# A change to a kernel

A Trainium2 kernel in raw Bass. Each change is traced through the code before it is run; then its result is given, and at the end why.

## The inputs

From the reference program:

~~~python
kernel_name = 'mk_sandwich_d1_jaxref_r8_d1d55c'
~~~

The reference program's inputs, by name, type and shape:

~~~text
L0_attn_x: float32 [4, 1024, 128]
L0_attn_W_dq: float32 [128, 32]
L0_attn_W_uq: float32 [32, 128]
L0_attn_W_dkv: float32 [128, 32]
L0_attn_W_uk: float32 [32, 128]
L0_attn_W_uv: float32 [32, 128]
L0_attn_W_o: float32 [128, 128]
L0_ffn_wqkv: float32 [2, 128, 1536]
L0_ffn_q_scale: float32 [2, 64]
L0_ffn_k_scale: float32 [2, 64]
L0_ffn_wo: float32 [2, 512, 128]
L0_ffn_ln_g: float32 [2, 128]
L0_ffn_ln_b: float32 [2, 128]
L0_ffn_w1: float32 [2, 128, 682]
L0_ffn_b1: float32 [2, 682]
L0_ffn_w2: float32 [2, 341, 128]
L0_ffn_b2: float32 [2, 128]
~~~

## The kernel

This version passes the check below. Parts that the changes do not touch are left out, as marked.

~~~python
from contextlib import ExitStack
import numpy as np
import concourse.bass as bass
from concourse import mybir
F32 = mybir.dt.float32
BF16 = mybir.dt.bfloat16
ALU = mybir.AluOpType
ACT = mybir.ActivationFunctionType
AX = mybir.AxisListType
B, S, D = 4, 1024, 128
P = 128
NT = B * S // P
TB = S // P
NCH = NT // 4
# ... lines 15 to 27 left out
DEPTH, HEADS, DH, WIN = 2, 8, 64, 64
INNER = HEADS * DH
QK_SCALE = 8.0
# ... lines 31 to 34 left out
def ge(eng, sem, count):
    if isinstance(count, int) and count <= 0:
# ... lines 37 to 46 left out
def project(nc, io, sb):
    with ExitStack() as ctx:
        def tile(name, shape, dt=F32):
            return ctx.enter_context(nc.sbuf_tensor(name, shape, dt))
        def sem(name):
            return ctx.enter_context(nc.semaphore(name))
# ... lines 53 to 65 left out
        psQK = ctx.enter_context(nc.psum_tensor("p_psQK", [P, 2, 512], F32))
# ... lines 67 to 72 left out
        qk_done, v_done, v_copied = sem("qk_done"), sem("v_done"), sem("v_copied")
# ... lines 74 to 79 left out
        def _(sp):
# ... lines 81 to 83 left out
            sp.dma_start(sb["x"][:, 8:NT, :], x_v[:, 8:NT, :]).then_inc(x_in[2], 16)
# ... lines 85 to 106 left out
        def _(act):
# ... lines 108 to 123 left out
            def high(c, par):
# ... lines 125 to 127 left out
                for w in range(2):
                    if c == 0:
                        act.wait_ge(w_copied, 3)
                    act.wait_ge(qk_done, 2 * c + w + 1)
                    act.activation(parts[:, place, w, 0, :], psQK[:, w, :], ACT.Copy).then_inc(hi_done, 1)
            def copy_v(c, par):
                act.wait_ge(v_done, c + 1)
                if isinstance(c, int) and c == 0:
                    act.wait_ge(ones_set, 3)
                for g in range(NG):
                    src = psV[:, :].rearrange("p (t g j d) -> p g t j d", t=4, g=NG, j=HG)[:, g]
                    dst = sb["v_all"][:, g, bass.ts(c, 4), :].rearrange("p t (j a) -> p t j a", a=VA)[:, :, :, 0:DK]
                    i = act.activation(dst, src, ACT.Copy)
                i.then_inc(v_copied, 1)
            act.wait_ge(down_turned, 1)
            act.activation(w_downT[:, :], psC[0:2 * DC, 0:P], ACT.Copy).then_inc(down_copied, 1)
            pipelined(act, NCH, 2, [(2, copy_xnT), (3, high), (1, normal), (3, copy_v)])
        @block.gpsimd
        def _(pool):
            pool.memset(sb["mhalf"], -0.5).then_inc(ones_set, 1)
            pool.memset(sb["eps"], EPS).then_inc(ones_set, 1)
            def powers(c, par):
                pool.wait_ge(mean_done, c + 1)
                at_least(pool, xn_done, 0, c, -1)
                pool.tensor_tensor(ve[:, par, :], mv[:, par, :, 1], sb["eps"][:, 0:4], ALU.add).then_inc(var_done, 1)
# ... lines 153 to 155 left out
            pipelined(pool, NCH, 2, [(0, powers)])
        @block.vector
        def _(dve):
            dve.memset(sb["v_flat"], 1.0).then_inc(ones_set, 1)
            def mean(c, par):
                if isinstance(c, int) and c < 3:
# ... lines 162 to 177 left out
            def cut(c, par, w):
                place = c % PARTS
                dve.wait_ge(hi_done, 2 * c + w + 1)
                dve.tensor_tensor(rem[:, par, w, :], psQK[:, w, :], parts[:, place, w, 0, :], ALU.subtract).then_inc(rem1_done, 1)
# ... lines 182 to 185 left out
            def copy_weights():
                dve.wait_ge(w_done, 1)
                for w in range(2):
                    dve.tensor_copy(w_heads[:, w, :].rearrange("p (g d j) -> p g d j", g=NG, j=HG),
                                    psQK[:, w, 0:D].rearrange("p (g j d) -> p g d j", g=NG, j=HG)).then_inc(w_copied, 1)
                dve.tensor_copy(w_heads[:, 2, :], psQK[:, 1, D:2 * D]).then_inc(w_copied, 1)
            def cut_q(c, par):
                if isinstance(c, int) and c == 0:
# ... lines 194 to 197 left out
            pipelined(dve, NCH, 2, [(3, cut_q), (1, shifts), (0, mean), (3, cut_k)])
        @block.tensor
        def _(pe):
# ... lines 201 to 203 left out
            pe.matmul(psQK[:, 0, 0:D], w_downT[0:DC, :], sb["w_uq"][0:DC, :], start=True, stop=True)
            pe.matmul(psQK[:, 1, 0:2 * D], w_downT[DC:2 * DC, :], sb["w_ukv"][DC:2 * DC, :], start=True, stop=True).then_inc(w_done, 1)
# ... lines 206 to 211 left out
            def heads(c, par):
                if isinstance(c, int) and c == 0:
                    pe.wait_ge(w_copied, 3)
                at_least(pe, xnT_copied, 0, c, 1)
                for w in range(2):
                    if not isinstance(c, int) or c > 0:
                        pe.wait_ge(rem1_done, 2 * c + w - 1)
                    pe.matmul(psQK[:, w, :], w_heads[:, w, :], xnT[:, par, :], start=True, stop=True).then_inc(qk_done, 1)
                if not isinstance(c, int) or c > 0:
# ... lines 221 to 224 left out
            pipelined(pe, NCH, 2, [(2, transposes), (3, heads)])
# ... lines 226 to 234 left out
def max_group(u):
    G = -1
# ... lines 237 to 248 left out
def nm_slot(s, half):
    G = nm_turn_group(s, half)
    before = sum(1 for s2 in range(NSTAGE) for h2 in range(2) if nm_turn_group(s2, h2) < G)
    return (G + 1) * HG + before
def max_slot(u):
    G = max_group(u)
    return u + sum(1 for e in range(NSTAGE) for qc in range(2) if o_turn_group(e, qc) < G)
def o_slot(e, qc):
    G = o_turn_group(e, qc)
# ... lines 258 to 260 left out
def attend(nc, io, sb):
    with ExitStack() as ctx:
        def tile(name, shape, dt=F32):
            return ctx.enter_context(nc.sbuf_tensor(name, shape, dt))
        def sem(name):
            return ctx.enter_context(nc.semaphore(name))
        NPROB, NRING, MRING = 5, 3, 4
# ... lines 268 to 275 left out
        psM = ctx.enter_context(nc.psum_tensor("a_psM", [P, MRING, 512], F32))
# ... lines 277 to 309 left out
        def _(pe):
# ... lines 311 to 330 left out
            def values(G):
                e, (qc, kt) = G // NGR, EXP_GROUPS[G % NGR]
                q0 = max(0, kt * P - 512 * qc)
                pe.wait_ge(e_read, exp_slot(G, HG - 1) + 1)
                if kt >= 4 * qc:
                    pe.wait_ge(masked, masks_until(G))
                if kt == 0:
                    ge(pe, o_copied, 2 * e + qc)
                col = ((e % NG) * NT + (e // NG) * TB + kt) * HG * VA
                for j in range(HG):
                    mm = pe.matmul(psO[32 * j:32 * j + 32, q0:512], v_flat[:, col + j * VA:col + j * VA + 32],
                                   prob[G % NPROB][:, j, 0:512 - q0], start=(kt == 0), stop=(kt == 4 * qc + 3),
                                   skip_group_check=True)
                mm.then_inc(av_done, 1)
# ... lines 345 to 363 left out
            for G in GROUPS:
# ... lines 365 to 377 left out
                if G % 2:
                    for behind in (AV_LAG + 1, AV_LAG):
                        if G >= behind:
                            values(G - behind)
            for G in GROUPS[-AV_LAG:]:
                values(G)
            turn_outputs(NSTAGE - 1, 1)
        @block.scalar
        def _(act):
            def exps(G, heads):
                qc, kt = EXP_GROUPS[G % NGR]
                w = 512 * (qc + 1) - max(512 * qc, kt * P)
                ge(act, av_done, G - NPROB + 1)
                for j in heads:
                    r = exp_slot(G, j)
                    act.wait_ge(e_ready, r + 1)
                    act.activation(prob[G % NPROB][:, j, 0:w], psE[:, r % NRING, 0:w], ACT.Exp, scale=SCALE0).then_inc(e_read, 1)
# ... lines 395 to 405 left out
            for G in GROUPS:
                e, n = G // NGR, G % NGR
                exps(G, range(2))
# ... lines 409 to 412 left out
                exps(G, range(2, HG))
# ... lines 414 to 419 left out
        def _(pool):
# ... lines 421 to 424 left out
            def cut_maxima(s, half):
                step = (2 * s + half) * 3
                tiles = slice(4 * half, 4 * half + 4)
                whole = nm[:, s % 2, 0, tiles, :].rearrange("p i j -> p (i j)")
# ... lines 429 to 435 left out
                pool.tensor_copy(part[0], whole).then_inc(nm_step, 1)
                pool.wait_ge(nm_step, step + 1)
                pool.tensor_tensor(nmr[:, half, :], whole, part[0], ALU.subtract).then_inc(nm_step, 1)
# ... lines 439 to 454 left out
        def _(dve):
            dve.wait_ge(sb["const_in"], 64)
            def maximum(u):
# ... lines 458 to 463 left out
                scores, low = psM[:, r % MRING, 0:n], nm[:, s % 2, kc, i, j:j + 1]
                if kc == i // 4:
                    dve.tensor_tensor_reduce(scores, scores, sb["mask_q"][:, 512 - n:512], -1.0, -3.0 * NEG, ALU.add, ALU.min, low).then_inc(m_read, 1)
                else:
                    dve.tensor_reduce(low, scores, AX.X, ALU.max, negate=True).then_inc(m_read, 1)
# ... lines 469 to 491 left out
def pipelined(eng, n, ring, steps):
    deepest = max(lag for lag, _ in steps)
    def slot(s, place, whole):
        for lag, fn in steps:
            if whole or 0 <= s - lag < n:
                fn(s - lag, (place - lag) % ring)
    for s in range(n + deepest):
        slot(s, s % ring, False)
def at_least(eng, sem, base, t, k):
    if isinstance(t, int) and t + k <= 0:
        return
    eng.wait_ge(sem, base + t + k)
WINDOW_LOADS = 16 * (4 + 4 * DEPTH)
def load_window_weights(sp, io, sb):
    loads = [(sb["cos"], io["c_cos"]), (sb["sin"], io["c_sin"]), (sb["mask_w"], io["c_mask_w"]), (sb["carry"], io["c_carry"])]
    for l in range(DEPTH):
        loads += [(sb["wqkv"][:, l * 3 * INNER:(l + 1) * 3 * INNER], io["wqkv"][l]),
                  (sb["wo"][:, l * 4 * D:(l + 1) * 4 * D].rearrange("p (c n) -> p c n", n=D), io["wo"][l].rearrange("(c p) n -> p c n", p=P))]
        loads += [(sb["scales"][:, l, w, :], io[name][l:l + 1, :].broadcast_to((P, DH))) for w, name in ((0, "q_scale"), (1, "k_scale"))]
# ... lines 511 to 528 left out
def mix(nc, io, sb):
    with ExitStack() as ctx:
        def tile(name, shape, dt=F32):
            return ctx.enter_context(nc.sbuf_tensor(name, shape, dt))
        def sem(name):
            return ctx.enter_context(nc.semaphore("m_" + name))
# ... lines 535 to 556 left out
        def _(pe):
# ... lines 558 to 570 left out
            pipelined(pe, NCH, 4, [(1, turn), (1, project_out)])
        @block.scalar
        def _(act):
# ... lines 574 to 587 left out
            pipelined(act, NCH, 4, [(1, copy), (3, normal_a), (5, layers_input)])
        @block.gpsimd
        def _(pool):
            def powers(w):
                def fn(c, p):
                    at_least(pool, mean_done[w], 0, c, 1)
                    at_least(pool, (an_done, xf_done)[w], 0, c, -3)
                    pool.tensor_tensor(ve[:, w, p, :], mv[:, w, p, :, 1], sb["eps"][:, 0:4], ALU.add).then_inc(var_done[w], 1)
# ... lines 596 to 598 left out
            pipelined(pool, NCH, 4, [(3, powers(1)), (1, powers(0))])
        @block.vector
        def _(dve):
# ... lines 602 to 622 left out
            def residual(c, r):
                p = r % 2
                at_least(dve, an_done, 0, c, 1)
                x = sb["x"][:, bass.ts(c, 4), :]
                dve.tensor_tensor(x, x, an[:, p, :, :], ALU.add).then_inc(x1_done, 1)
                at_least(dve, x1_done, 0, c, 1)
                moments(1, c, r, lambda t: sb["x"][:, c * 4 + t, :])
            pipelined(dve, NCH, 4, [(1, moments_a), (3, residual), (4, shifts_x), (2, shifts_a)])
def window(nc, io, sb, layer):
    base = layer * NT
    with ExitStack() as ctx:
        def tile(name, shape, dt=F32):
            return ctx.enter_context(nc.sbuf_tensor(f"{name}{layer}", shape, dt))
        def sem(name):
            return sb["kept"]("w_" + name)
        wqkv, wo = sb["wqkv"], sb["wo"]
        cos, sin = tile("w_cos", [P, TB, 2, DH]), tile("w_sin", [P, TB, 2, DH])
        hT = tile("w_hT", [P, 2, P + 1])
# ... lines 641 to 647 stand in the diff
        vb = [tile(f"w_vb{r}_", [P, INNER]) for r in range(4)]
        bias = tile("w_bias", [P, 2, HEADS])
        den, rden = tile("w_den", [P, 2, HEADS]), tile("w_rden", [P, 2, HEADS])
        prob = tile("w_prob", [P, 2, 2, 4, P])
        pT = tile("w_pT", [P, 2, 4, P])
        oT = tile("w_oT", [P, 4, P])
        psQK = ctx.enter_context(nc.psum_tensor(f"w_psQK_{layer}", [P, 2, 512], F32))
        psV = ctx.enter_context(nc.psum_tensor(f"w_psV_{layer}", [P, 512], F32))
        psT = ctx.enter_context(nc.psum_tensor(f"w_psT_{layer}", [P, 2, 512], F32))
        psS = ctx.enter_context(nc.psum_tensor(f"w_psS_{layer}", [P, 2, 512], F32))
        psO = ctx.enter_context(nc.psum_tensor(f"w_psO_{layer}", [P, 512], F32))
        w_in, tables, zeroed = sb["w_in"], sem("tables"), sem("zeroed")
        vb_in = [sem(f"vb_in{r}") for r in range(4)]
        xT_done, hT_copied, carried = sem("xT_done"), sem("hT_copied"), sem("carried")
        qk_done, v_done, sq_done, ss_done, ssm_done, rn_done = (sem(x) for x in ("qk_done", "v_done", "sq_done", "ss_done", "ssm_done", "rn_done"))
        v_copied, raw_done, t1_done, t2_done, rot_done, unit_done = (sem(x) for x in ("v_copied", "raw_done", "t1_done", "t2_done", "rot_done", "unit_done"))
        qkT_done, qT_copied, kT_copied = sem("qkT_done"), sem("qT_copied"), sem("kT_copied")
        s_done, bias_done, exp_done = sem("s_done"), sem("bias_done"), sem("exp_done")
        rden_done, prob_done = sem("rden_done"), sem("prob_done")
        pT_done, pT_copied = [sem("pT_done0"), sem("pT_done1")], [sem("pT_copied0"), sem("pT_copied1")]
        av_done, oT_copied, y_done, xf_done = sem("av_done"), sem("oT_copied"), sem("y_done"), sem("xf_done")
        block = ctx.enter_context(nc.Block())
        def halves(eng, s, t, k):
            if isinstance(t, int) and 2 * t + k <= 0:
# ... lines 672 to 679 stand in the diff
                at_least(sp, v_copied, base, t, 1)
                halves(sp, av_done, t, -4)
                sp.dma_start(vb[r][WIN:P, :], v[r][0:WIN, :]).then_inc(vb_in[r], 16)
                sp.dma_start(vb[(r + 1) % 4][0:WIN, :], v[r][WIN:P, :]).then_inc(vb_in[r], 16)
            sp.wait_ge(zeroed, layer * 4 + 4)
            for t in range(NT):
                if t == 8:
                    load_mlp_weights(nc, sp, io, sb, layer)
                spread_v(t, t % 4)
        @block.tensor
        def _(pe):
            def turn_x(t, r):
                at_least(pe, pT_copied[0], base, t, -4)
                at_least(pe, hT_copied, base, t, 0)
                pe.transpose(psT[:, 0, 0:P], sb["xf"][:, t, :], sb["ident"]).then_inc(xT_done, 1)
            def project_qk(t, r, w):
                if w == 0:
# ... lines 697 to 702 stand in the diff
                pe.matmul(psV[:, :], hT[:, r % 2, 0:P], wqkv[:, bass.ds(layer * (3 * INNER) + 2 * INNER, INNER)], start=True, stop=True).then_inc(v_done, 1)
            def turn_qk(t, r):
                at_least(pe, unit_done, base, t, 1)
                at_least(pe, hT_copied, base, t, 4 if not isinstance(t, int) else min(4, NT - t))
                at_least(pe, pT_copied[1], base, t, -1)
                for w in range(2):
                    for c in range(4):
                        i = pe.transpose(psT[:, w, c * P:(c + 1) * P], rot[:, r % 2, w * INNER + c * P:w * INNER + (c + 1) * P], sb["ident"])
                i.then_inc(qkT_done, 1)
            def scores(t, r):
                p = r % 2
                at_least(pe, qT_copied, base, t, 1)
                at_least(pe, kT_copied, base, t, 1)
                halves(pe, exp_done, t, 0)
                for w in range(2):
                    pe.matmul(psS[:, w, :].rearrange("p (c k) -> p c k", c=4), sb["ident_b"],
                              sb["mask_w"][:, t % TB, :].unsqueeze(1).broadcast_to((P, 4, P)), start=True, stop=False, skip_group_check=True)
                half, first = t // TB % 2, t % TB * P
                for c in range(4):
                    cols = slice(c * P, (c + 1) * P)
                    for u in range(2):
                        for w in range(2):
                            rows = slice(DH * w, DH * w + DH)
                            i = pe.matmul(psS[WIN * u:WIN * u + WIN, w, cols], qT[rows, p, c, WIN * u:WIN * u + WIN],
                                          kT[rows, half, c, first + WIN * u:first + WIN * u + P], start=False, stop=True, skip_group_check=True)
# ... lines 728 to 737 stand in the diff
            def values(t, r, b):
                at_least(pe, pT_copied[b], base, t, 1)
                if b == 0:
                    at_least(pe, xf_done, base, t, 0)
                    pe.wait_ge(vb_in[r], (base + t - r) * 8 + 32)
                    if not isinstance(t, int) or t > 0:
                        rb = (r - 1) % 4
                        pe.wait_ge(vb_in[rb], (base + t - 1 - rb) * 8 + 32)
                for u, src in ((0, vb[r]), (1, v[r])):
                    for i4 in range(4):
                        h = 4 * b + i4
                        c, w = h // 2, h % 2
                        i = pe.matmul(psO[DH * w:DH * w + DH, c * P + WIN * u:c * P + WIN * (u + 1)], src[:, h * DH:(h + 1) * DH],
                                      pT[:, b, i4, WIN * u:WIN * (u + 1)], start=True, stop=True, skip_group_check=True)
                i.then_inc(av_done, 1)
            def out(t, r):
                at_least(pe, oT_copied, base, t, 1)
# ... lines 755 to 787 stand in the diff
            def copy_hT(t, r):
                p = r % 2
                at_least(act, xT_done, base, t, 1)
                at_least(act, v_done, base, t, -1)
                at_least(act, carried, base, t, 0)
                act.activation(hT[0:WIN, p, 0:P], psT[0:WIN, 0, 0:P], ACT.Copy)
# ... lines 794 to 801 stand in the diff
                at_least(act, ss_done, base, t, 0)
                act.activation(sq[:, :], raw[:, r % 2, :], ACT.Square).then_inc(sq_done, 1)
            def copy_v(t, r):
                at_least(act, v_done, base, t, 1)
                halves(act, av_done, t, -6)
                if not isinstance(t, int) or t >= 4:
                    act.wait_ge(vb_in[r], (base + t - r) * 8)
                act.activation(v[r][:, :], psV[:, :], ACT.Copy).then_inc(v_copied, 1)
            def copy_qT(t, r):
                at_least(act, qkT_done, base, t, 1)
                act.activation(qT[:, r % 2, :, :], psT[:, 0, :].rearrange("p (c n) -> p c n", c=4), ACT.Copy).then_inc(qT_copied, 1)
            def exps(t, r, w):
                p = r % 2
                halves(act, bias_done, t, w + 1)
                for c in range(4):
                    n = 4 * w + c
                    i = act.activation(prob[:, p, w, c, :], psS[:, w, c * P:(c + 1) * P], ACT.Exp,
                                       bias=bias[:, p, n:n + 1], accum_out=den[:, p, n:n + 1])
                i.then_inc(exp_done, 1)
            def copy_pT(t, r):
                at_least(act, pT_done[0], base, t, 1)
                halves(act, av_done, t, -1)
                act.activation(pT[:, 0, :, :], psT[:, 0, :].rearrange("p (b n) -> p b n", b=4), ACT.Copy).then_inc(pT_copied[0], 1)
            def copy_oT(t, r):
# ... lines 826 to 855 stand in the diff
            def rotate(t, r):
                at_least(pool, raw_done, base, t, 1)
                at_least(pool, rot_done, base, t, 0)
                out, src = (x.rearrange("p (w h u d) -> p w h u d", w=2, h=HEADS, u=2) for x in (t2[:, :], raw[:, r % 2, :]))
                for half in range(2):
                    for w in range(2):
                        tab = sin[:, t % TB, w, half * 32:half * 32 + 32].unsqueeze(1).broadcast_to((P, HEADS, 32))
                        i = pool.tensor_tensor(out[:, w, :, half, :], src[:, w, :, 1 - half, :], tab, ALU.mult)
                i.then_inc(t2_done, 1)
# ... lines 865 to 877 stand in the diff
            dve.memset(kT[:, :, :, 0:WIN], 0.0).then_inc(zeroed, 1)
            dve.memset(vb[0][0:WIN, :], 0.0).then_inc(zeroed, 1)
            dve.memset(ss[:, :, :, 1], 1e-24).then_inc(zeroed, 1)
            dve.wait_ge(w_in, WINDOW_LOADS)
            for w in range(2):
                sc = sb["scales"][:, bass.ds(layer, 1), w, :].broadcast_to((P, TB, DH))
                dve.tensor_tensor(cos[:, :, w, :], sb["cos"][:, :, w, :], sc, ALU.mult).then_inc(tables, 1)
                for half in range(2):
                    sc = sb["scales"][:, bass.ds(layer, 1), w, 32 - 32 * half:64 - 32 * half].broadcast_to((P, TB, 32))
                    part = slice(32 * half, 32 * half + 32)
                    dve.tensor_tensor(sin[:, :, w, part], sb["sin"][:, :, w, part], sc, ALU.mult).then_inc(tables, 1)
            dve.wait_ge(zeroed, layer * 4 + 4)
            dve.wait_ge(tables, layer * 6 + 6)
            def carry(t, r):
                p = r % 2
                at_least(dve, hT_copied, base, t, 0)
                at_least(dve, v_done, base, t, -1)
                dve.tensor_scalar(hT[WIN:P, p, 0:1], hT[WIN:P, 1 - p, P:P + 1], sb["carry"][WIN:P, bass.ds(t % TB, 1)], None,
                                  ALU.mult).then_inc(carried, 1)
            def sums(t, r):
                at_least(dve, sq_done, base, t, 1)
                dve.tensor_reduce(ss[:, r % 2, :, 0], sq[:, :].rearrange("p (h d) -> p h d", d=DH), AX.X, ALU.add).then_inc(ss_done, 1)
                at_least(dve, ss_done, base, t, 1)
# ... lines 901 to 909 stand in the diff
                at_least(dve, rn_done, base, t, 1)
                at_least(dve, rot_done, base, t, 1)
                both = rot[:, p, :].rearrange("p (h d) -> p h d", d=DH)
                dve.tensor_tensor(both, both, rn[:, p, :].unsqueeze(2).broadcast_to((P, 16, DH)), ALU.mult).then_inc(unit_done, 1)
            def copy_kT(t, r):
                at_least(dve, qkT_done, base, t, 1)
                dve.tensor_copy(kT[:, t // TB % 2, :, WIN + t % TB * P:WIN + t % TB * P + P],
                                psT[:, 1, :].rearrange("p (c n) -> p c n", c=4)).then_inc(kT_copied, 1)
            def maxima(t, r, w):
                p = r % 2
                halves(dve, s_done, t, w + 1)
                ns = slice(4 * w, 4 * w + 4)
                halves(dve, exp_done, t, w - 3)
                dve.tensor_reduce(bias[:, p, ns], psS[:, w, :].rearrange("p (c k) -> p c k", c=4), AX.X, ALU.max, negate=True).then_inc(bias_done, 1)
            def copy_pT(t, r):
                at_least(dve, pT_done[1], base, t, 1)
                halves(dve, av_done, t, 0)
                dve.tensor_copy(pT[:, 1, :, :], psT[:, 1, :].rearrange("p (b n) -> p b n", b=4)).then_inc(pT_copied[1], 1)
            def divide(t, r):
                p = r % 2
                halves(dve, exp_done, t, 2)
                dve.reciprocal(rden[:, p, :], den[:, p, :]).then_inc(rden_done, 1)
                at_least(dve, rden_done, base, t, 1)
                pr = prob[:, p, :, :, :].rearrange("p w c k -> p (w c) k")
                dve.tensor_tensor(pr, pr, rden[:, p, :].unsqueeze(2).broadcast_to((P, HEADS, P)), ALU.mult).then_inc(prob_done, 1)
# ... lines 935 to 966 stand in the diff
    with ExitStack() as ctx:
        def tile(name, shape, dt=F32):
            return ctx.enter_context(nc.sbuf_tensor(f"{name}{layer}", shape, dt))
        def sem(name):
            return sb["kept"]("f_" + name)
        w1, w2, b1, b2, lg, lb, shift, carry = (sb[x] for x in ("w1", "w2", "b1", "b2", "lg", "lb", "shift", "carry_m"))
        stats, mv = tile("f_stats", [P, 2, 4, 2, 6]), tile("f_mv", [P, 2, 4, 2])
        ve, rstd = tile("f_ve", [P, 2, 4]), tile("f_rstd", [P, 2, 4])
        hn, hT = tile("f_hn", [P, 2, 4, D]), tile("f_hT", [P, 2, 512])
        gate, act_t = tile("f_gate", [HC, 3, 512]), tile("f_act", [HC, 2, 3, 512])
        last = tile("f_last", [P, NCH + 1, WIN])
        psH = ctx.enter_context(nc.psum_tensor(f"f_psH_{layer}", [P, 2, 512], F32))
        psT = ctx.enter_context(nc.psum_tensor(f"f_psT_{layer}", [P, 512], F32))
# ... lines 980 to 986 left out
        def units(eng, s, c, k, per=3):
            if isinstance(c, int) and per * c + k <= 0:
# ... lines 989 to 992 left out
        def _(pe):
            def shift_half(c, r):
# ... lines 995 to 998 left out
                pe.matmul(out[:, 0, :], carry[:, :], last[:, c, :], start=False, stop=False, skip_group_check=True)
                pe.matmul(out[:, 1:4, :], carry[:, :], sb["xf"][:, bass.ds(c * 4, 3), WIN:D], start=False, stop=True, skip_group_check=True).then_inc(shifted, 1)
# ... lines 1001 to 1028 left out
            pipelined(pe, NCH, 2, [(0, shift_half), (3, down), (1, turn), (2, up)])
        @block.gpsimd
        def _(pool):
            def powers(c, r):
                p = r % 2
                at_least(pool, mean_done, base, c, 1)
                pool.tensor_tensor(ve[:, p, :], mv[:, p, :, 1], sb["eps"][:, 0:4], ALU.add).then_inc(var_done, 1)
                at_least(pool, var_done, base, c, 1)
                pool.tensor_tensor(rstd[:, p, :], ve[:, p, :], sb["mhalf"][:, 0:4], ALU.pow).then_inc(rstd_done, 1)
            pipelined(pool, NCH, 2, [(0, powers)])
        @block.scalar
        def _(act):
# ... lines 1041 to 1051 left out
            pipelined(act, NCH, 2, [(1, affine), (2, gelu)])
        @block.vector
        def _(dve):
# ... lines 1055 to 1074 left out
            def gated(c, r):
                p = r % 2
                for m in range(3):
# ... lines 1078 to 1082 left out
                    dve.scalar_tensor_tensor(out=act_t[0:M, p, m, :], in0=psU[0:M, (2 * m + 1) % 3, :], scalar=b1[0:M, 0, m:m + 1],
                                             in1=gate[0:M, m, :], op0=ALU.add, op1=ALU.mult).then_inc(act_done, 1)
            def residual(c, r):
                xs = sb["xf"][:, bass.ts(c, 4), :]
                at_least(dve, y_done, base, c, 1)
                dve.tensor_tensor(xs, xs, psY[:, r % 2, :].rearrange("p (t n) -> p t n", t=4), ALU.add).then_inc(y_added, 1)
                at_least(dve, y_added, base, c, 1)
                dve.tensor_tensor(xs, xs, b2[:, :].unsqueeze(1).broadcast_to((P, 4, D)), ALU.add).then_inc(xf_done, 1)
# ... lines 1091 to 1096 left out
            pipelined(dve, NCH, 2, [(3, residual), (0, statistics), (2, gated), (0, norm)])
def last_norm(nc, io, sb):
    with ExitStack() as ctx:
        def tile(name, shape, dt=F32):
            return ctx.enter_context(nc.sbuf_tensor(name, shape, dt))
        def sem(name):
            return ctx.enter_context(nc.semaphore("l_" + name))
# ... lines 1104 to 1120 left out
        def _(pool):
            def powers(c, r):
                p = r % 2
                at_least(pool, mean_done, 0, c, 1)
                pool.tensor_tensor(ve[:, p, :], mv[:, p, :, 1], sb["eps"][:, 0:4], ALU.add).then_inc(var_done, 1)
                at_least(pool, var_done, 0, c, 1)
                pool.tensor_tensor(rstd[:, p, :], ve[:, p, :], sb["mhalf"][:, 0:4], ALU.pow).then_inc(rstd_done, 1)
            pipelined(pool, NCH, 2, [(0, powers)])
        @block.vector
        def _(dve):
# ... lines 1131 to 1140 left out
            def finish(c, r):
# ... lines 1142 to 1147 left out
                if not isinstance(c, int) or c >= 2:
                    dve.wait_ge(y_out[p], (c - p) * 8)
                dve.tensor_tensor(y[:, p, :, :], yn[:, p, :, :], sb["x"][:, bass.ts(c, 4), :], ALU.add).then_inc(y_done, 1)
            pipelined(dve, NCH, 2, [(0, moments), (1, finish)])
def latent_attention_and_window_layers(nc, io):
    io["q_parts"] = nc.dram_tensor("q_parts", (B, NG, 3, DK, HG, S), BF16).ap()
    io["k_parts"] = nc.dram_tensor("k_parts", (B, NG, DK, 3, HG, S), BF16).ap()
    with ExitStack() as ctx:
        def tile(name, shape, dt=F32):
            return ctx.enter_context(nc.sbuf_tensor(name, shape, dt))
        sb = {
            "x": tile("x_sb", [P, NT, D])[:, :, :],
# ... lines 1160 to 1164 left out
            "carry": tile("carry", [P, TB])[:, :],
            "xf": tile("xf_sb", [P, NT, D])[:, :, :],
            "o_tok": tile("o_tok", [P, NT, D])[:, :, :],
            "w_o": tile("w_o", [P, D])[:, :],
        }
        with ExitStack() as first:
            def early(name, shape, dt=F32):
                return first.enter_context(nc.sbuf_tensor(name, shape, dt))[:]
# ... lines 1173 to 1177 left out
            sb["v_flat"] = early("v_all", [P, NG * NT * HG * VA + VPAD])
            sb["v_all"] = sb["v_flat"][:, 0:NG * NT * HG * VA].rearrange("p (g t a) -> p g t a", g=NG, t=NT)
# ... lines 1180 to 1188 left out
        sb["wqkv"], sb["wo"] = tile("w_wqkv", [P, DEPTH * 3 * INNER])[:, :], tile("w_wo", [P, DEPTH * 4 * D])[:, :]
        sb["scales"] = tile("w_scales", [P, DEPTH, 2, DH])[:, :, :, :]
        sb["cos"], sb["sin"] = tile("cos_given", [P, TB, 2, DH])[:, :, :, :], tile("sin_given", [P, TB, 2, DH])[:, :, :, :]
# ... lines 1192 to 1207 left out
def constants():
# ... lines 1209 to 1225 left out
    half = np.arange(0, DH, 2, dtype=f)
    inv = (f(1.0) / np.power(f(10000.0), half / f(DH))).astype(f)
    t = np.arange(S, dtype=f)
    freqs = (t[:, None] * inv[None, :]).astype(f)
    base = ((half + f(0.4 * DH)) / f(1.4 * DH)).astype(f)
# ... lines 1231 to 1234 left out
    cosines = np.stack([two(cos * scale, cos * scale) * f(QK_SCALE), two(cos / scale, cos / scale)], 1)
    sines = np.stack([two(-sin * scale, sin * scale) * f(QK_SCALE), two(-sin / scale, sin / scale)], 1)
    for name, x in (("c_cos", cosines), ("c_sin", sines)):
        c[name] = np.ascontiguousarray(x.reshape(TB, P, 2, DH).transpose(1, 0, 2, 3).astype(f))
# ... lines 1239 to 1256 left out
~~~

## The check

Each version is built for the chip and then run in the instruction-level simulator with its race detector on. The run must end, and the outputs must be finite and agree with the reference within bounds. A version can fail by a data race, a semaphore race, a deadlock, NaN or inf, wrong values, a read of memory that it has not written, or a refusal by the build. The simulator fills memory that was never written with NaN and refuses most reads of bytes that still belong to an earlier tile. The race detector takes semaphore waits and drains, with what follows from them, as order. Queue order serves between TensorE's matmuls and transposes, except in the row-tile case below; on another engine it does not order a compute instruction's write after an earlier compute instruction's read, whatever the distance. It also counts as data races, when nothing orders them, two engines on one PSUM bank and 32-partition quadrant, reads included; two matmuls from different row tiles of one tiling mode into one bank and quadrant; and two Pool instructions in which different Q7 cores both read or both write the same 16 partitions, the cores being counted from each operand's start partition. A wait on an engine's compute instruction covers its earlier compute instructions. Most reads of SBUF or PSUM bytes last written under another tensor's name are refused, padding included.

## Change 1, to the kernel above

~~~diff
--- before.py
+++ after.py
@@ -641,7 +641,7 @@
         sq = tile("w_sq", [P, 2 * INNER])
         ss, ssm, rn = tile("w_ss", [P, 2, 16, 2]), tile("w_ssm", [P, 2, 16]), tile("w_rn", [P, 2, 16])
         raw = tile("w_raw", [P, 2, 2 * INNER])
-        t1, t2 = tile("w_t1", [P, 2 * INNER]), tile("w_t2", [P, 2 * INNER])
+        t1, t2 = tile("w_t1", [P, 2, 2 * INNER]), tile("w_t2", [P, 2 * INNER])
         rot = tile("w_rot", [P, 2, 2 * INNER])
         qT, kT = tile("w_qT", [P, 2, 4, P]), tile("w_kT", [P, 2, 4, WIN + S])
         v = [tile(f"w_v{r}_", [P, INNER]) for r in range(4)]
@@ -672,8 +672,8 @@
                 return
             eng.wait_ge(s, base * 2 + t * 2 + k)
         def slots(eng, slot):
-            for s in range(NT + 4):
-                slot(s, s % 4, False)
+            for s in range(-2, NT + 3):
+                slot(s)
         @block.sync
         def _(sp):
             def spread_v(t, r):
@@ -697,6 +697,7 @@
                     at_least(pe, hT_copied, base, t, 1)
                     at_least(pe, carried, base, t, 1)
                     at_least(pe, raw_done, base, t, 0)
+                    at_least(pe, t1_done, base, t, 0)
                 pe.matmul(psQK[:, w, :], hT[:, r % 2, 0:P], wqkv[:, bass.ds(layer * (3 * INNER) + w * INNER, INNER)], start=True, stop=True).then_inc(qk_done, 1)
             def project_v(t, r):
                 at_least(pe, v_copied, base, t, 0)
@@ -728,10 +729,8 @@
                 i.then_inc(s_done, 2)
             def turn_p(t, r, b):
                 p = r % 2
-                if b == 0:
-                    at_least(pe, prob_done, base, t, 1)
-                    for copied in (qT_copied, kT_copied):
-                        at_least(pe, copied, base, t, 1 if isinstance(t, int) and t == NT - 1 else 2)
+                at_least(pe, prob_done, base, t, 1)
+                at_least(pe, qT_copied if b == 0 else kT_copied, base, t, 1 if t == NT - 1 else 2)
                 for i4 in range(4):
                     i = pe.transpose(psT[:, b, i4 * P:(i4 + 1) * P], prob[:, p, i4 % 2, 2 * b + i4 // 2, :], sb["ident"])
                 i.then_inc(pT_done[b], 1)
@@ -755,33 +754,31 @@
                 for c in range(4):
                     i = pe.matmul(psO[:, 0:P], oT[:, c, :], wo[:, bass.ds(layer * (4 * D) + c * D, D)], start=(c == 0), stop=(c == 3), skip_group_check=True)
                 i.then_inc(y_done, 1)
-            def slot(s, r, whole):
+            def slot(s):
                 def runs(t):
-                    return whole or 0 <= t < NT
-                r2, r3 = (r - 2) % 4, (r - 3) % 4
-                if runs(s):
-                    project_qk(s, r, 0)
-                    project_qk(s, r, 1)
+                    return 0 <= t < NT
+                if runs(s - 3):
+                    out(s - 3, (s - 3) % 4)
+                if runs(s - 1):
+                    turn_qk(s - 1, (s - 1) % 4)
                 if runs(s - 2):
-                    turn_qk(s - 2, r2)
-                if runs(s - 4):
-                    out(s - 4, r)
-                if runs(s):
-                    project_v(s, r)
+                    turn_p(s - 2, (s - 2) % 4, 0)
+                if runs(s - 1):
+                    scores(s - 1, (s - 1) % 4)
                 if runs(s - 2):
-                    scores(s - 2, r2)
-                if runs(s - 3):
-                    turn_p(s - 3, r3, 0)
-                    turn_p(s - 3, r3, 1)
-                if runs(s - 3):
-                    values(s - 3, r3, 0)
+                    turn_p(s - 2, (s - 2) % 4, 1)
+                    values(s - 2, (s - 2) % 4, 0)
+                if runs(s + 3):
+                    turn_x(s + 3, (s + 3) % 4)
+                if runs(s - 2):
+                    values(s - 2, (s - 2) % 4, 1)
+                if runs(s + 1):
+                    project_v(s + 1, (s + 1) % 4)
                 if runs(s + 2):
-                    turn_x(s + 2, (r + 2) % 4)
-                if runs(s - 3):
-                    values(s - 3, r3, 1)
+                    project_qk(s + 2, (s + 2) % 4, 0)
+                    project_qk(s + 2, (s + 2) % 4, 1)
             pe.wait_ge(w_in, WINDOW_LOADS)
             turn_x(0, 0)
-            turn_x(1, 1)
             slots(pe, slot)
         @block.scalar
         def _(act):
@@ -794,8 +791,7 @@
                 act.activation(hT[WIN:P, p, 1:P + 1], psT[WIN:P, 0, 0:P], ACT.Copy).then_inc(hT_copied, 1)
             def copy_raw(t, r):
                 halves(act, qk_done, t, 2)
-                for used in (t1_done, t2_done):
-                    at_least(act, used, base, t, -1)
+                at_least(act, t2_done, base, t, -1)
                 act.activation(raw[:, r % 2, :].rearrange("p (w n) -> p w n", w=2), psQK[:, :, :], ACT.Copy).then_inc(raw_done, 1)
             def squares(t, r):
                 at_least(act, raw_done, base, t, 1)
@@ -826,30 +822,27 @@
                 halves(act, av_done, t, 2)
                 at_least(act, y_done, base, t, 0)
                 act.activation(oT[:, :, :], psO[:, :].rearrange("p (c n) -> p c n", c=4), ACT.Copy).then_inc(oT_copied, 1)
-            def slot(s, r, whole):
+            def slot(s):
                 def runs(t):
-                    return whole or 0 <= t < NT
-                r2, r3 = (r - 2) % 4, (r - 3) % 4
+                    return 0 <= t < NT
+                if runs(s + 2):
+                    copy_hT(s + 2, (s + 2) % 4)
                 if runs(s):
-                    copy_raw(s, r)
+                    copy_v(s, s % 4)
+                if runs(s + 1):
+                    copy_raw(s + 1, (s + 1) % 4)
+                if runs(s - 1):
+                    copy_qT(s - 1, (s - 1) % 4)
                 if runs(s - 2):
-                    copy_qT(s - 2, r2)
-                if runs(s):
-                    squares(s, r)
-                    copy_v(s, r)
-                if runs(s - 3):
-                    copy_pT(s - 3, r3)
+                    copy_pT(s - 2, (s - 2) % 4)
+                if runs(s + 1):
+                    squares(s + 1, (s + 1) % 4)
+                if runs(s - 1):
+                    exps(s - 1, (s - 1) % 4, 0)
+                    exps(s - 1, (s - 1) % 4, 1)
                 if runs(s - 2):
-                    exps(s - 2, r2, 0)
-                if runs(s + 2):
-                    copy_hT(s + 2, (r + 2) % 4)
-                if runs(s - 3):
-                    copy_oT(s - 3, r3)
-                if runs(s - 2):
-                    exps(s - 2, r2, 1)
+                    copy_oT(s - 2, (s - 2) % 4)
             act.wait_ge(zeroed, layer * 4 + 4)
-            copy_hT(0, 0)
-            copy_hT(1, 1)
             slots(act, slot)
         @block.gpsimd
         def _(pool):
@@ -865,13 +858,15 @@
                 at_least(pool, t1_done, base, t, 1)
                 at_least(pool, t2_done, base, t, 1)
                 at_least(pool, qkT_done, base, t, -1)
-                pool.tensor_tensor(rot[:, r % 2, :], t1[:, :], t2[:, :], ALU.add).then_inc(rot_done, 1)
+                pool.tensor_tensor(rot[:, r % 2, :], t1[:, r % 2, :], t2[:, :], ALU.add).then_inc(rot_done, 1)
             def norms(t, r):
                 at_least(pool, ssm_done, base, t, 1)
                 at_least(pool, unit_done, base, t, -1)
                 pool.tensor_tensor(rn[:, r % 2, :], ssm[:, r % 2, :], sb["mhalf"][:, 0:16], ALU.pow).then_inc(rn_done, 1)
             pool.wait_ge(tables, layer * 6 + 6)
-            pipelined(pool, NT, 4, [(1, norms), (0, rotate)])
+            for t in range(NT):
+                norms(t, t % 4)
+                rotate(t, t % 4)
         @block.vector
         def _(dve):
             dve.memset(hT[WIN:P, 1, P:P + 1], 0.0).then_inc(zeroed, 1)
@@ -901,9 +896,9 @@
                 at_least(dve, rn_done, base, t, -1)
                 dve.tensor_reduce(ssm[:, r % 2, :], ss[:, r % 2, :, :], AX.X, ALU.max).then_inc(ssm_done, 1)
             def cosines(t, r):
-                at_least(dve, raw_done, base, t, 1)
-                at_least(dve, rot_done, base, t, 0)
-                dve.tensor_tensor(t1[:, :].rearrange("p (w h d) -> p w h d", w=2, d=DH), raw[:, r % 2, :].rearrange("p (w h d) -> p w h d", w=2, d=DH),
+                halves(dve, qk_done, t, 2)
+                at_least(dve, rot_done, base, t, -1)
+                dve.tensor_tensor(t1[:, r % 2, :].rearrange("p (w h d) -> p w h d", w=2, d=DH), psQK[:, :, :].rearrange("p w (h d) -> p w h d", d=DH),
                                   cos[:, t % TB, :, :].unsqueeze(2).broadcast_to((P, 2, HEADS, DH)), ALU.mult).then_inc(t1_done, 1)
             def normalise(t, r):
                 p = r % 2
@@ -935,32 +930,30 @@
             def residual(t, r):
                 at_least(dve, y_done, base, t, 1)
                 dve.tensor_tensor(sb["xf"][:, t, :], sb["xf"][:, t, :], psO[:, 0:P], ALU.add).then_inc(xf_done, 1)
-            def slot(s, r, whole):
+            def slot(s):
                 def runs(t):
-                    return whole or 0 <= t < NT
-                r2, r3 = (r - 2) % 4, (r - 3) % 4
+                    return 0 <= t < NT
+                if runs(s - 1):
+                    normalise(s - 1, (s - 1) % 4)
                 if runs(s - 2):
-                    copy_kT(s - 2, r2)
+                    divide(s - 2, (s - 2) % 4)
                 if runs(s - 3):
-                    divide(s - 3, r3)
-                if runs(s - 4):
-                    residual(s - 4, r)
-                if runs(s):
-                    cosines(s, r)
+                    residual(s - 3, (s - 3) % 4)
+                if runs(s - 1):
+                    copy_kT(s - 1, (s - 1) % 4)
+                if runs(s + 1):
+                    cosines(s + 1, (s + 1) % 4)
+                if runs(s - 1):
+                    maxima(s - 1, (s - 1) % 4, 0)
                 if runs(s - 2):
-                    maxima(s - 2, r2, 0)
-                if runs(s + 2):
-                    carry(s + 2, (r + 2) % 4)
-                if runs(s - 3):
-                    copy_pT(s - 3, r3)
+                    copy_pT(s - 2, (s - 2) % 4)
                 if runs(s - 1):
-                    normalise(s - 1, (r - 1) % 4)
-                if runs(s - 2):
-                    maxima(s - 2, r2, 1)
-                if runs(s):
-                    sums(s, r)
+                    maxima(s - 1, (s - 1) % 4, 1)
+                if runs(s + 1):
+                    sums(s + 1, (s + 1) % 4)
+                if runs(s + 3):
+                    carry(s + 3, (s + 3) % 4)
             carry(0, 0)
-            carry(1, 1)
             slots(dve, slot)
 def mlp(nc, io, sb, layer):
     base = layer * NCH
~~~

### Trace

1. The hunks in order:
   - `t1` becomes `[P, 2, 2*INNER]`, 4 KiB more per partition.
   - `slots` runs s = -2..NT+2 and drops the ring argument.
   - `project_qk` gains `at_least(pe, t1_done, base, t, 0)` (psQK).
   - `turn_p` splits the qT_copied and kT_copied waits over b.
   - The PE slot is reordered and the prologue `turn_x(1, 1)` goes.
   - `copy_raw` loses its t1_done wait and keeps t2_done.
   - The Act slot is reordered and its two prologue copies go.
   - Pool writes rot from `t1[:, r % 2, :]` and runs norms(t), rotate(t).
   - `cosines` reads psQK instead of raw, waits on qk_done, and relaxes rot_done from t to t-1.
   - The DVE slot is reordered and the prologue `carry(1, 1)` goes.

2. Start, hT. Does the shorter prologue starve anything? PE issues turn_x(0). Slot -2 then gives turn_x(1) and project_qk(0), slot -1 gives turn_x(2), project_v(0) and project_qk(1), and slot 0 gives turn_x(3), project_v(1) and project_qk(2). Act runs copy_hT(0) in slot -2, copy_hT(1) in -1 and copy_hT(2) in 0. DVE runs carry(0), then carry(1) in slot -2 and carry(2) in -1. turn_x(1) needs hT_copied 1, which copy_hT(0) gives after xT_done 1. copy_hT(2) needs v_done 1 (project_v(0), PE slot -1) and carried 2. project_qk(2) needs hT_copied 3, which copy_hT(2) supplies. Every source lies earlier, so the start moves.

3. hT reuse. copy_hT(t) overwrites hT[t%2], last read by project_qk(t-2) and project_v(t-2). The new order still has qk(t-2) before v(t-2), so `v_done` at t-1 covers both. carry(t) reads column P of the other buffer, and copy_hT(t+1) waits for carried t+1. Closed.

4. psT bank 0. In slot s the writers are turn_qk(s-1), turn_p(s-2,0) and turn_x(s+3).
   - turn_qk with t = s-1 waits hT_copied t+4 = s+3, which is copy_hT(s+2), for the turn_x issued in slot s-1.
   - turn_p(s-2,0) waits qT_copied t+2 = s, the copy of s-1.
   - turn_x(s+3) waits pT_copied[0] at t-4 = s-1, the copy of s-2.
   - At t = NT-1 turn_p asks for only 1, and turn_qk caps its count at NT.

   The bank is handed over each time.

5. psT bank 1. turn_qk(s-1) waits pT_copied[1] at t-1 = s-2, the copy of s-3. turn_p(s-2,1) waits kT_copied s, the copy of s-1. The prob_done wait is now in both calls. Closed.

6. psQK is the place with a new reader. The write is `pe.matmul(psQK[:, w, :], ...).then_inc(qk_done, 1)`. Two reads follow it:
   - Act: `halves(act, qk_done, t, 2)`, `at_least(act, t2_done, base, t, -1)`, then `act.activation(raw[...], psQK[:, :, :], ACT.Copy)`.
   - DVE: `halves(dve, qk_done, t, 2)`, `at_least(dve, rot_done, base, t, -1)`, then a tensor_tensor with input `psQK[:, :, :].rearrange(...)`.

   Write after read closes: project_qk(t) waits raw_done t and t1_done t. Operand legality also closes, since DVE may take one PSUM input and cos is in SBUF.

7. Are the two reads ordered with each other? Take t = 0 in layer 0. Both wait qk_done >= 2, while t2_done and rot_done with t+k = -1 return early. Act reaches copy_raw(0) in slot -1 after copy_hT(1), and DVE reaches cosines(0) in slot -1 after carry(1). carry(1) waits for hT_copied 1, which copy_hT(0) posts, before copy_raw(0) on Act. copy_hT(1) waits carried 1, which carry(0) posts, before cosines(0). Neither chain passes through the other read. Both start after the same pair of matmuls, with the same banks 0 and 1 and all 128 partitions.

8. Does some later wait order them at a middle trip, say t = 5 (slot 4)? Act asks for t2_done 4, that is rotate(3), whose t2 write depends on neither read of 5. DVE asks for rot_done 4, the add of tile 3. DVE's earlier waits in slot 4 are rn_done 4 and rot_done 4 (tile 3), exp_done 6, rden_done 3, y_done 2 and qkT_done 4. qkT_done 4 leads through turn_qk(3), which waits hT_copied 7, so copy_hT(6), and that stands before copy_raw(5) on Act. The converse also fails: Act's copy_hT(6) wants carried 6, posted by carry(5) in DVE slot 2. At the last t the form is the same. The old cosines waited raw_done t+1 but read only raw, so psQK had Act as its single reader.

9. Does a read beside a read count? The Trainium skill's PSUM page says ScalarE and VectorE on one bank and 32-partition quadrant at once raise PSUM_COLLISION, reads against reads included, with wrong data for the readers. The check counts it as a race as well. This one is followed to the failure.

10. t1 and rot. cosines(t) overwrites t1[t%2], read by rot add t-2, and rot_done at t-1 covers it. copy_raw(t) overwrites raw[t%2], read by rotate(t-2), covered by t2_done t-1, and by squares(t-2). squares is on Act, where queue order does not cover it. However, squares(t-1) waits ss_done t-1, the sums of t-2, which follow sq_done t-1. It precedes copy_raw(t) on Act, so this closes.

11. Deadlock in a steady slot s. Act copy_hT(s+2) needs turn_x(s+2), v(s) and carry(s+1), all from earlier slots. PE project_v(s+1) needs copy_v(s), which needs v(s). DVE divide(s-2) needs exps from Act slot s-1, and residual(s-3) needs out, first in PE slot s. Pool norms(t) needs ssm(t) from DVE slot t-1, and rotate(t) then feeds normalise(t) in DVE slot t+1. No cycle appears.

12. Space. t1 adds 4 KiB, and the total cannot be formed because allocations are left out.

13. Weighing. The handovers in steps 2 to 5, 10 and 11 hold. The unordered pair of psQK reads by copy_raw and cosines exists at the first tile and at every later one, released by the same qk_done value. The forecast is a data race, a PSUM bank conflict on psQK at t = 0.

Verdict before the run: it fails with a data race (chance of passing: 4 in 100).

### Result

The version failed with a data race.

~~~text
PsumBankConflict: PSUM bank conflict (core 0): Activation READ(w_psQK_0) and the earlier DVE READ(w_psQK_0) both use PSUM bank 0, partitions 0-31, and nothing orders them: the earlier instruction is DVE instruction #1673 and engine Activation is only synchronized with DVE instructions through #1671.
Prior Instruction I-14540 : DVE TensorTensor wait:S[w_qk_done]>=2 out=[dt.float32@w_t10_set:[[2048, 128], [1, 1024]]] in=[dt.float32@w_psQK_0_set:[[1024, 128], [1, 1024]], dt.float32@w_cos0_set:[[1024, 128], [64, 2], [0, 8], [1, 64]]] op=AluOpType.mult  update:S[w_t1_done]++1
Current Instruction I-13075 : ACT Activation wait:S[w_qk_done]>=2 out=[dt.float32@w_raw0_set:[[2048, 128], [1, 1024]]] in=[dt.float32@w_psQK_0_set:[[1024, 128], [1, 1024]], 0, 1, 0] func=ActivationFunctionType.Copy  update:S[w_raw_done]++1
~~~

## Trying a fix

Steps 6 to 8 found this fault. Act I-13075 is copy_raw(0) and DVE I-14540 is cosines(0), both released by w_qk_done>=2. Act is synchronized only through DVE #1671, short of #1673, so the two reads of w_psQK_0 bank 0 stay unordered.

~~~diff
--- before.py
+++ after.py
@@ -897,5 +897,5 @@
                 dve.tensor_reduce(ssm[:, r % 2, :], ss[:, r % 2, :, :], AX.X, ALU.max).then_inc(ssm_done, 1)
             def cosines(t, r):
-                halves(dve, qk_done, t, 2)
+                at_least(dve, raw_done, base, t, 1)
                 at_least(dve, rot_done, base, t, -1)
                 dve.tensor_tensor(t1[:, r % 2, :].rearrange("p (w h d) -> p w h d", w=2, d=DH), psQK[:, :, :].rearrange("p w (h d) -> p w h d", d=DH),
~~~

raw_done at t+1 comes from copy_raw(t), itself after both matmuls, so cosines(t) reads psQK after Act has finished and t1_done still guards the next write. The new risk is a cycle: in slot s copy_raw(s+1) needs project_qk(s+1), project_v(s), rotate(s-1) and carry(s+1), all fed from earlier slots, never from cosines(s+1). Space is unchanged. The rest of the reordering, checked bank by bank, shows no second fault, though the first could hide one. Chance of passing: 90 in 100.

The patched version passed the check.

The run confirms that the `raw_done` wait orders the two psQK reads, that no later fault was hidden behind them, and that no deadlock follows; the patched version was not run on a chip. It cures the fault with no more order than the bank needs. It gives up the overlap of `copy_raw(t)` with `cosines(t)`. `cosines` still reads psQK. The printed lines show no second place to mend.

## Why change 1 failed

The rule comes from the check's text: two engines on one PSUM bank and 32-partition quadrant need an order between them, reads included. A shared wait on the matmuls orders each read after the write only. Before the change `cosines` read `raw` in SBUF after `raw_done`, so Activation was the only reader of psQK.

A chip would be harmed where the two reads overlap in time: the Trainium skill's PSUM page reports that a ScalarE read with a VectorE read on one bank and quadrant raises PSUM_COLLISION, and that colliding readers mostly get wrong data. This kernel on a chip: not run.

The trace in hindsight. The forecast was right, both in the kind of failure and in the tile. Step 7 decided it, by showing that neither `carried` nor `hT_copied` leads through the other read. Step 8 holds for t = 5, and step 9 supplied the rule.

The patched version keeps the new slot order, the doubled `t1` and the shortened prologue, and it passed. That settles, for the simulator, the handovers closed in steps 2 to 5, 10 and 11, and the space sum that step 12 could not form because allocations are left out. No run tested those hunks alone.

To carry over. When a change adds a second engine that reads a PSUM bank, as when an operand is moved from an SBUF copy to the PSUM tile it was copied from, check that waits, directly or through other engines, order the new read against the other engine's read of the same bank and quadrant; waiting on the same matmul semaphore orders both after the write but not with each other.
